# A change to a kernel

A Trainium2 kernel in Tile. Each change is traced through the code before it is run; then its result is given, and at the end why.

## The inputs

From the reference program:

~~~python
kernel_name = 'mk_adaln_d2_jaxref_r8_933be4'
~~~

The reference program's inputs, by name, type and shape:

~~~text
L0_attn_x: float32 [4, 1024, 128]
L0_attn_Wq: float32 [128, 128]
L0_attn_bq: float32 [128]
L0_attn_Wk: float32 [128, 128]
L0_attn_bk: float32 [128]
L0_attn_Wv: float32 [128, 128]
L0_attn_bv: float32 [128]
L0_attn_Wo: float32 [128, 128]
L0_attn_bo: float32 [128]
L0_ffn_gate_w: float32 [16, 128]
L0_ffn_gate_bias: float32 [16]
L0_ffn_w1: float32 [16, 64, 128]
L0_ffn_w2: float32 [16, 128, 64]
L0_ffn_w3: float32 [16, 64, 128]
L0_ffn_ws1: float32 [64, 128]
L0_ffn_ws2: float32 [128, 64]
L0_ffn_ws3: float32 [64, 128]
L0_c: float32 [4, 128]
L0_wmod: float32 [128, 768]
L1_attn_w_qkv: float32 [384, 128]
L1_attn_w_out: float32 [128, 128]
L1_ffn_wqkv: float32 [2, 128, 1536]
L1_ffn_q_scale: float32 [2, 64]
L1_ffn_k_scale: float32 [2, 64]
L1_ffn_wo: float32 [2, 512, 128]
L1_ffn_ln_g: float32 [2, 128]
L1_ffn_ln_b: float32 [2, 128]
L1_ffn_w1: float32 [2, 128, 682]
L1_ffn_b1: float32 [2, 682]
L1_ffn_w2: float32 [2, 341, 128]
L1_ffn_b2: float32 [2, 128]
L1_c: float32 [4, 128]
L1_wmod: float32 [128, 768]
~~~

## The kernel

This version passes the check below. Parts that the changes do not touch are left out, as marked.

~~~python
from contextlib import ExitStack
import numpy as np
import concourse.bass as bass
import concourse.tile as tile
from concourse import mybir
from concourse._compat import with_exitstack
from concourse.masks import make_identity
F32 = mybir.dt.float32
BF16 = mybir.dt.bfloat16
AF = mybir.ActivationFunctionType
ALU = mybir.AluOpType
AX = mybir.AxisListType
PSUM = bass.MemoryType.PSUM
P = 128
B, N, D = 4, 1024, 128
NT = N // P
BLK = 512
NB = N // BLK
NEG = -1.0e30
H0 = 16
E, INTER, TOPK, NG, TOPG = 16, 64, 4, 4, 2
PREFIX = 16
HEADS, DH, DEPTH = 8, 64, 2
# ... lines 24 to 29 stand in the diff
    for u in units:
        live.append(u)
        live = [x for x in live if next(x, u) is None]
    while live:
        live = [x for x in live if next(x, live) is None]
@with_exitstack
def adaln_blocks(ctx: ExitStack, tc: tile.TileContext, a: dict, out: bass.AP):
    nc = tc.nc
    pe, act, dve, pool = nc.tensor, nc.scalar, nc.vector, nc.gpsimd
    cp = ctx.enter_context(tc.tile_pool(name="const", bufs=1))
    res = ctx.enter_context(tc.tile_pool(name="res", bufs=1))
    def const(name, shape, dtype=F32):
        return cp.tile(shape, dtype, tag=name, name=name)
    def const0(name, shape):
        return c0.tile(shape, F32, tag=name, name=name)
    def bc(ap, shape):
        return ap.unsqueeze(len(ap.shape)).to_broadcast(shape)
    hp = ctx.enter_context(tc.tile_pool(name="hT", bufs=1))
    ctx0 = ctx.enter_context(ExitStack())
    c0 = ctx0.enter_context(tc.tile_pool(name="const0", bufs=1))
    xp = ctx0.enter_context(tc.tile_pool(name="xin", bufs=2))
    xin = []
    def load_x(b):
        t = xp.tile([P, NT, D], F32, tag="xin", name=f"xin{b}")
        nc.sync.dma_start(out=t, in_=a["x"][b * N : (b + 1) * N, :].rearrange("(t p) d -> p t d", p=P))
        xin.append(t)
    load_x(0)
    cT = const("cT", [P, 2, B])
    nc.scalar.dma_start(out=cT, in_=a["cT"])
    wmod = const0("wmod", [P, 2, 6 * D])
    nc.scalar.dma_start(out=wmod, in_=a["wmod"])
    wqv = const0("wqv", [P, 2, D])
    nc.scalar.dma_start(out=wqv, in_=a["wqv"])
    rows = const("rows", [P, R_END])
    nc.scalar.dma_start(out=rows, in_=a["rows"].partition_broadcast(P))
    cols = const("cols", [P, V_END])
# ... lines 66 to 82 stand in the diff
    pool.memset(ones, 1.0)
    eps = const("eps", [P, 1])
    pool.memset(eps, 1e-5)
    xT = [res.tile([P, N], F32, tag=f"xT{b}", name=f"xT{b}") for b in range(B)]
    mods = []
    with tc.tile_pool(name="modps", bufs=2, space=PSUM) as mp:
        sc = const("sc", [P, 2, B])
        act.activation(sc, cT, AF.Silu)
        for blk in range(2):
            ps = mp.tile([P, 6, B], F32, tag="mod", name=f"modps{blk}")
            for j in range(6):
                pe.matmul(ps[:, j, :], lhsT=wmod[:, blk, j * D : (j + 1) * D], rhs=sc[:, blk, :], start=True, stop=True)
            m = const(f"mod{blk}", [P, 6, B])
            dve.tensor_copy(m, ps)
            for j in (1, 4):
                dve.tensor_scalar(m[:, j, :], m[:, j, :], 1.0, None, ALU.add)
            for j in (2, 5):
                sgn = cp.tile([P, B], F32, tag=f"sgn{blk}{j}", name=f"sgn{blk}{j}")
                dve.tensor_scalar(sgn, m[:, j, :], 0.0, 2.0, ALU.is_ge, ALU.mult)
                mag = cp.tile([P, B], F32, tag=f"mag{blk}{j}", name=f"mag{blk}{j}")
                dve.tensor_scalar(mag, m[:, j, :], -1.0, None, ALU.mult)
                dve.tensor_tensor(mag, mag, m[:, j, :], ALU.max)
                dve.tensor_scalar(mag, mag, 0.25, None, ALU.max)
                dve.scalar_tensor_tensor(m[:, j, :], sgn, -1.0, mag, ALU.add, ALU.mult)
            mods.append(m)
    def layernorm(pp, wp, src, dst, scale, bias, name):
# ... lines 109 to 111 left out
        dve.tensor_tensor(xc, src, mean, ALU.subtract)
# ... lines 113 to 119 left out
        act.activation(sd, var[:, 0:4], AF.Sqrt, bias=eps)
# ... lines 121 to 128 left out
        act.activation(dst, xc, AF.Identity, bias=bias, scale=scale)
    def ln_all(src, jscale, jbias, m, pp, wp, name, before=None):
        hs = [hp.tile([P, N], F32, tag=f"hT{b}", name=f"{name}{b}") for b in range(B)]
# ... lines 132 to 141 left out
        return hs
    m = mods[0]
    with tc.tile_pool(name="p0", bufs=4, space=PSUM) as pp, tc.tile_pool(name="w0", bufs=3) as wp:
        def to_features(b, k):
            if k == 0 and b + 2 < B:
                load_x(b + 2)
            tp = pp.tile([P, BLK], F32, tag="tr", name=f"xtr_{b}_{k}")
            for i in range(4):
                pe.transpose(tp[:, i * P : (i + 1) * P], xin[b][:, 4 * k + i, :], ident)
            dve.tensor_copy(xT[b][:, k * BLK : (k + 1) * BLK], tp)
        hT = ln_all(xT, 1, 0, m, pp, wp, "h0", to_features)
# ... lines 153 to 160 left out
    w2 = const0("w2", [P, E // 2, D])
# ... lines 162 to 164 left out
    ws2 = const0("ws2", [INTER, D])
    nc.sync.dma_start(out=ws2, in_=a["ws2"])
    wqkv1 = const("wqkv1", [P, 3, D])
    nc.scalar.dma_start(out=wqkv1, in_=a["wqkv1"])
    wout1 = const("wout1", [P, D])
    nc.scalar.dma_start(out=wout1, in_=a["wout1"])
    tab = const("tab", [P, 2, NT, 2, DH])
    nc.sync.dma_start(out=tab, in_=a["tab"])
    wl = []
    for l in range(DEPTH):
        w = [const(f"wqkv_{l}", [P, 3, HEADS * DH]), const(f"wo_{l}", [P, 4, D]), const(f"w1_{l}", [P, 2 * HID]), const(f"w2_{l}", [P, 3, D])]
        nc.sync.dma_start(out=w[0], in_=a["wqkv"][l].rearrange("p (i c) -> p i c", i=3))
        nc.sync.dma_start(out=w[1], in_=a["wo"][l].rearrange("(c p) d -> p c d", p=P))
        nc.sync.dma_start(out=w[2], in_=a["mw1"][l])
# ... lines 179 to 191 stand in the diff
        tc.tile_pool(name="p1b", bufs=2, space=PSUM) as pmid,
        tc.tile_pool(name="p1c", bufs=2, space=PSUM) as pctx,
        tc.tile_pool(name="w1a", bufs=3) as wp,
    ):
        gabo = const("gabo", [P, B])
        dve.tensor_scalar(gabo, m[:, 2, :], cols[:, V_BO : V_BO + 1], None, ALU.mult)
        def linear(b, k, qT, cps):
            nm = f"{b}_{k}"
            ps = pqv.tile([P, 4, 2, D], F32, tag="qv", name=f"qv_{nm}")
            for i in range(4):
                t = 4 * k + i
                pe.matmul(ps[:, i, :, :], lhsT=hT[b][:, t * P : (t + 1) * P], rhs=wqv, start=True, stop=True)
            q = wp.tile([P, 4, D], F32, tag="q", name=f"q_{nm}")
            dve.tensor_tensor(q, ps[:, :, 0, :], rows[:, R_BQ : R_BQ + D].unsqueeze(1).to_broadcast([P, 4, D]), ALU.add)
            v = wp.tile([P, 4, D + 1], F32, tag="v", name=f"v_{nm}")
            pool.memset(v[:, :, D : D + 1], 1.0)
            dve.tensor_tensor(v[:, :, 0:D], ps[:, :, 1, :], rows[:, R_BV : R_BV + D].unsqueeze(1).to_broadcast([P, 4, D]), ALU.add)
            qg = q.rearrange("p i (h e) -> p (i h) e", e=8)
            red = wp.tile([P, 4 * H0], F32, tag="red", name=f"red_{nm}")
            dve.tensor_reduce(red, qg, AX.X, ALU.max)
            pool.tensor_tensor(qg, qg, bc(red, [P, 4 * H0, 8]), ALU.subtract)
            act.activation(q, q, AF.Exp)
            yield
            sm = wp.tile([P, 4 * H0], F32, tag="sm", name=f"sm_{nm}")
            dve.tensor_reduce(sm, qg, AX.X, ALU.add)
            dve.reciprocal(sm, sm)
            dve.scalar_tensor_tensor(qg, qg, s_attn, bc(sm, [P, 4 * H0, 8]), ALU.mult, ALU.mult)
            ek = wp.tile([P, 4, D], F32, tag="ek", name=f"ek_{nm}")
            act.activation(ek, q, AF.Exp)
            yield
            tp = pmid.tile([P, BLK], F32, tag="mid", name=f"qtr_{nm}")
            for i in range(4):
                pe.transpose(tp[:, i * P : (i + 1) * P], q[:, i, :], ident)
            act.copy(qT[:, k * BLK : (k + 1) * BLK], tp)
# ... lines 226 to 229 left out
            rs = wp.tile([P, 1], F32, tag="rs", name=f"rs_{b}")
# ... lines 231 to 235 left out
            tp = pmid.tile([P, BLK], F32, tag="mid", name=f"cxtr_{b}")
# ... lines 237 to 240 left out
            mps = pmid.tile([P, BLK], F32, tag="mid", name=f"mps_{b}")
# ... lines 242 to 247 left out
                ops = pmid.tile([P, BLK], F32, tag="mid", name=f"o0_{b}_{n}")
# ... lines 249 to 259 left out
    with tc.tile_pool(name="p2", bufs=4, space=PSUM) as pp, tc.tile_pool(name="w2a", bufs=3) as wp:
        hT = ln_all(xT, 4, 3, m, pp, wp, "h1")
    with (
        tc.tile_pool(name="p3", bufs=1, space=PSUM) as pgate,
        tc.tile_pool(name="p4", bufs=2, space=PSUM) as pp,
        tc.tile_pool(name="p4y", bufs=1, space=PSUM) as py,
        tc.tile_pool(name="w3", bufs=2) as wr,
        tc.tile_pool(name="w4", bufs=3) as wp,
    ):
# ... lines 269 to 284 left out
        def route(b):
# ... lines 286 to 294 left out
            kg = rank(gm, NG, triG, f"g{b}")
# ... lines 296 to 298 left out
            sg = sb.rearrange("p t (g e) -> p (t g) e", g=NG)
# ... lines 300 to 306 left out
        def experts(b, k, c, y):
            s = slice(k * BLK, (k + 1) * BLK)
            nm = f"{b}_{k}_{c}"
# ... lines 310 to 312 left out
            wb = ws13[:, 1, :] if shared else w3[:, c * P : (c + 1) * P]
            h1 = pp.tile([P, BLK], F32, tag="h1", name=f"h1_{nm}")
            pe.matmul(h1[:r], lhsT=wa, rhs=hT[b][:, s], start=True, stop=True)
            h3 = pp.tile([P, BLK], F32, tag="h3", name=f"h3_{nm}")
            pe.matmul(h3[:r], lhsT=wb, rhs=hT[b][:, s], start=True, stop=True)
            u = wp.tile([P, BLK], F32, tag="u", name=f"u_{nm}")
            act.activation(u[:r], h1[:r], AF.Silu)
            g = wp.tile([P, BLK], F32, tag="g", name=f"g_{nm}")
            dve.tensor_tensor(g[:r], u[:r], h3[:r], ALU.mult)
            if not shared:
                ce = wp.tile([P, 4, 2, INTER], F32, tag="ce", name=f"ce_{nm}")
                w = combs[b][:, 4 * k : 4 * k + 4, 2 * c : 2 * c + 2]
                pool.tensor_copy(ce, bc(w, [P, 4, 2, INTER]))
                cw = pp.tile([P, BLK], F32, tag="cw", name=f"cw_{nm}")
                for i in range(4):
                    pe.transpose(cw[:, i * P : (i + 1) * P], ce[:, i, :, :].rearrange("p j e -> p (j e)"), ident)
                dve.tensor_tensor(g, g, cw, ALU.mult)
            yield
            pe.matmul(y, lhsT=ws2 if shared else w2[:, c, :], rhs=g[:r], start=(c == 0), stop=shared)
            if shared:
                dve.scalar_tensor_tensor(xT[b][:, s], y, m[:, 5, b : b + 1], xT[b][:, s], ALU.mult, ALU.add)
        def expert_units():
            route(0)
            for b in range(B):
                for k in range(NB):
                    if k == NB - 1 and b + 1 < B:
                        route(b + 1)
                    y = py.tile([P, BLK], F32, tag="y", name=f"y_{b}_{k}")
                    for c in range(E // 2 + 1):
                        yield experts(b, k, c, y)
        staggered(expert_units())
    ctx0.close()
    m = mods[1]
# ... lines 346 to 472 stand in the diff
        h = wp.tile([P, N], F32, tag="hs", name=f"hs_{nm}")
        pool.memset(h[64:128, 0:1], 0.0)
        dve.tensor_copy(h[0:64, :], yT[b][0:64, :])
        dve.tensor_copy(h[64:128, 1:N], yT[b][64:128, 0 : N - 1])
        return h
    for l in range(DEPTH):
        wqkv, wo, w1l, w2l = wl[l]
        with (
            tc.tile_pool(name=f"p8s{l}", bufs=3, space=PSUM) as pscore,
            tc.tile_pool(name=f"p8m{l}", bufs=5, space=PSUM) as pmid,
            tc.tile_pool(name=f"w8t{l}", bufs=1) as wt,
            tc.tile_pool(name=f"w8r{l}", bufs=6) as ring,
            tc.tile_pool(name=f"w8{l}", bufs=2) as wp,
        ):
            ab = wt.tile([P, 2, NT, 2, DH], F32, tag="ab", name=f"ab_{l}")
            qk0 = R_QK + l * 2 * DH
            f = "p t w e -> p t (w e)"
            pool.tensor_tensor(
                ab[:, 0].rearrange(f), tab[:, 0].rearrange(f), rows[:, qk0 : qk0 + 2 * DH].unsqueeze(1).to_broadcast([P, NT, 2 * DH]), ALU.mult
            )
            for w in range(2):
                for half in range(2):
                    to, of = slice(32 * half, 32 * half + 32), qk0 + w * DH + 32 - 32 * half
                    pool.tensor_tensor(
                        ab[:, 1, :, w, to], tab[:, 1, :, w, to], rows[:, of : of + 32].unsqueeze(1).to_broadcast([P, NT, 32]), ALU.mult
                    )
            kept = {}
            def project(b, t, w, hs):
                nt = f"{l}_{b}_{t}_{w}"
                ps = pmid.tile([P, BLK], F32, tag="mid", name=f"qk_{nt}")
                pe.matmul(ps, lhsT=hs[:, t * P : (t + 1) * P], rhs=wqkv[:, w, :], start=True, stop=True)
# ... lines 504 to 507 left out
                dve.tensor_reduce(rn, sq, AX.X, ALU.add)
                dve.tensor_scalar(rn, rn, 1.0e-24, None, ALU.max)
                act.activation(rn, rn, AF.Sqrt)
                dve.reciprocal(rn, rn)
                qn = wp.tile([P, HEADS, DH], F32, tag="qn", name=f"qn_{nt}", bufs=4)
                dve.tensor_tensor(qn, ph, bc(rn, [P, HEADS, DH]), ALU.mult)
                rb = wp.tile([P, HEADS, DH], F32, tag="rb", name=f"rb_{nt}", bufs=3)
                for half in range(2):
                    to, of = slice(32 * half, 32 * half + 32), slice(32 - 32 * half, 64 - 32 * half)
                    sin = ab[:, 1, t, w, to].unsqueeze(1).to_broadcast([P, HEADS, 32])
                    pool.tensor_tensor(rb[:, :, to], qn[:, :, of], sin, ALU.mult)
                dve.tensor_tensor(qn, qn, ab[:, 0, t, w, :].unsqueeze(1).to_broadcast([P, HEADS, DH]), ALU.mult)
                qf, rf = qn.rearrange("p h e -> p (h e)"), rb.rearrange("p h e -> p (h e)")
                pool.tensor_tensor(qf, qf, rf, ALU.add)
                yield
                yield
                tp = pmid.tile([P, BLK], F32, tag="mid", name=f"qktr_{nt}")
                for i in range(4):
                    pe.transpose(tp[:, i * P : (i + 1) * P], qf[:, i * P : (i + 1) * P], ident)
                o = ring.tile([P, 4, P], F32, tag=f"qk{w}", name=f"qkT_{nt}")
                act.copy(o.rearrange("p i q -> p (i q)"), tp)
                kept[b, t, w] = o
            def values(b, t, hs):
                nt = f"{l}_{b}_{t}"
                ps = pmid.tile([P, BLK], F32, tag="mid", name=f"v_{nt}")
                pe.matmul(ps, lhsT=hs[:, t * P : (t + 1) * P], rhs=wqkv[:, 2, :], start=True, stop=True)
                v = ring.tile([P, HEADS, DH + 1], F32, tag="v", name=f"vs_{nt}")
                pool.memset(v[:, :, DH : DH + 1], 1.0)
                act.copy(v[:, :, 0:DH], ps.rearrange("p (h e) -> p h e", e=DH))
                ve = ring.tile([P, HEADS, DH + 1], F32, tag="ve", name=f"ve_{nt}")
                pool.tensor_copy(ve[0:64], v[0:64])
                if t == 0:
                    pool.memset(ve[64:128], 0.0)
                else:
                    pool.tensor_copy(ve[64:128], kept[b, t - 1, "v"][64:128])
                kept[b, t, "v"], kept[b, t, "ve"] = v, ve
                yield
            def attend(b, t, j):
                nt = f"{l}_{b}_{t}_{j}"
# ... lines 547 to 553 stand in the diff
                    pe.matmul(S[0:64, h, 0:64], lhsT=q[rw, h, 0:64], rhs=k[rw, h, 0:64], start=False, stop=last and t == 0)
                    if t > 0:
                        kb = kept[b, t - 1, 1]
                        pe.matmul(S[0:64, h, 64:128], lhsT=q[rw, h, 0:64], rhs=kb[rw, h, 64:128], start=False, stop=last)
                    pe.matmul(S[64:128, h, :], lhsT=q[rw, h, 64:128], rhs=k[rw, h, :], start=False, stop=last)
                nmx = wp.tile([P, 4], F32, tag="nmx", name=f"nmx_{nt}", bufs=4)
                dve.tensor_reduce(nmx, S, AX.X, ALU.max)
                dve.tensor_scalar(nmx, nmx, -8.0, None, ALU.mult)
                pr = wp.tile([P, 4, P], F32, tag="pr", name=f"pr_{nt}", bufs=3)
                for h in range(4):
                    act.activation(pr[:, h, :], S[:, h, :], AF.Exp, bias=nmx[:, h : h + 1], scale=8.0)
                yield
                yield
                tp = pmid.tile([P, BLK], F32, tag="mid", name=f"ptr_{nt}")
                for h in range(4):
                    pe.transpose(tp[:, h * P : (h + 1) * P], pr[:, h, :], ident)
                pt = wp.tile([P, 4, P], F32, tag="pt", name=f"pt_{nt}", bufs=3)
                dve.tensor_copy(pt.rearrange("p h q -> p (h q)"), tp)
                yield
                yield
                o = pmid.tile([P, BLK], F32, tag="mid", name=f"o_{nt}")
                o = o[:, 0 : 4 * (DH + 1)].rearrange("p (h e) -> p h e", e=DH + 1)
                for h in range(4):
                    for half, vv in ((0, kept[b, t, "ve"]), (1, kept[b, t, "v"])):
                        qs = slice(64 * half, 64 * half + 64)
                        pe.matmul(o[qs, h, :], lhsT=pt[:, h, qs], rhs=vv[:, 2 * h + j, :], start=True, stop=True)
                rs = wp.tile([P, 4, 1], F32, tag="rs", name=f"rs_{nt}", bufs=4)
                dve.reciprocal(rs, o[:, :, DH : DH + 1])
                if j == 0:
                    kept[b, t, "o"] = wp.tile([P, 4, 2, DH], F32, tag="on", name=f"on_{nt}", bufs=3)
                on = kept[b, t, "o"]
                dve.tensor_tensor(on[:, :, j, :], o[:, :, 0:DH], rs.to_broadcast([P, 4, DH]), ALU.mult)
# ... lines 586 to 588 left out
                tp = pmid.tile([P, BLK], F32, tag="mid", name=f"otr_{nt}")
                for i in range(4):
                    pe.transpose(tp[:, i * P : (i + 1) * P], on[:, i, :, :].rearrange("p j e -> p (j e)"), ident)
                i = t % 4
                if i == 0:
                    kept[b, "os"] = wp.tile([P, 4, BLK], F32, tag="os", name=f"os_{nt}")
                os = kept[b, "os"]
# ... lines 596 to 600 left out
                yp = pmid.tile([P, BLK], F32, tag="mid", name=f"yp_{nt}")
# ... lines 602 to 604 left out
            def local_units():
                ahead = 3
                hs = None
                for n in range(B * NT + ahead):
                    b, t = divmod(n, NT)
                    if b < B:
                        if t == 0:
                            hs = shifted(wp, b, f"a{l}_{b}")
# ... lines 613 to 620 left out
        with (
            tc.tile_pool(name=f"p9l{l}", bufs=2, space=PSUM) as pp,
            tc.tile_pool(name=f"p9{l}", bufs=2, space=PSUM) as pag,
            tc.tile_pool(name=f"w9h{l}", bufs=1) as whn,
            tc.tile_pool(name=f"w9{l}", bufs=3) as wp,
        ):
            hn = [whn.tile([P, N], F32, tag=f"hn{b}", name=f"hn{l}_{b}") for b in range(B)]
            def norm_units():
                for b in range(B):
                    hs = shifted(wp, b, f"m{l}_{b}")
# ... lines 631 to 634 left out
            def mlp(b, k, j, r, y):
                s = slice(k * BLK, (k + 1) * BLK)
                nm = f"{l}_{b}_{k}_{j}"
                ap = pag.tile([P, BLK], F32, tag="a", name=f"a_{nm}")
                pe.matmul(ap[:r], lhsT=w1l[:, j * P : j * P + r], rhs=hn[b][:, s], start=True, stop=True)
                gp = pag.tile([P, BLK], F32, tag="g", name=f"gm_{nm}")
                pe.matmul(gp[:r], lhsT=w1l[:, HID + j * P : HID + j * P + r], rhs=hn[b][:, s], start=True, stop=True)
                ba, bg = V_B1 + 6 * l + j, V_B1 + 6 * l + 3 + j
                g = wp.tile([P, BLK], F32, tag="ge", name=f"ge_{nm}")
                act.activation(g[:r], gp[:r], AF.Gelu, bias=cols[:r, bg : bg + 1])
                u = wp.tile([P, BLK], F32, tag="um", name=f"um_{nm}")
                dve.scalar_tensor_tensor(u[:r], ap[:r], cols[:r, ba : ba + 1], g[:r], ALU.add, ALU.mult)
                yield
                pe.matmul(y, lhsT=w2l[:r, j, :], rhs=u[:r], start=(j == 0), stop=(j == 2))
                if j == 2:
                    dve.scalar_tensor_tensor(yT[b][:, s], y, cols[:, V_B2 + l : V_B2 + l + 1], yT[b][:, s], ALU.add, ALU.add)
            def mlp_units():
                for b in range(B):
                    for k in range(NB):
                        y = pag.tile([P, BLK], F32, tag="y", name=f"ym{l}_{b}_{k}")
# ... lines 655 to 658 left out
    with tc.tile_pool(name="p10", bufs=4, space=PSUM) as pp, tc.tile_pool(name="w10", bufs=3) as wp:
        for b in range(B):
            for k in range(NB):
                s = slice(k * BLK, (k + 1) * BLK)
                dve.scalar_tensor_tensor(xT[b][:, s], yT[b][:, s], m[:, 5, b : b + 1], xT[b][:, s], ALU.mult, ALU.add)
                tp = pp.tile([P, BLK], F32, tag="tr", name=f"otr_{b}_{k}")
                for i in range(4):
                    pe.transpose(tp[:, i * P : (i + 1) * P], xT[b][:, k * BLK + i * P : k * BLK + (i + 1) * P], ident)
                o = wp.tile([P, 4, D], F32, tag="o", name=f"out_{b}_{k}")
                act.copy(o.rearrange("p t d -> p (t d)"), tp)
                r0 = b * N + k * BLK
                nc.sync.dma_start(out=out[r0 : r0 + BLK, :].rearrange("(t p) d -> p t d", p=P), in_=o)
def _masks():
    p = np.arange(P)[:, None]
    s = np.arange(P)[None, :]
# ... lines 674 to 691 stand in the diff
    return np.concatenate(parts)[None, :].astype(np.float32)
def _rotary():
    f = np.float32
    half = np.arange(0, DH, 2, dtype=f)
    inv = (f(1.0) / f(10000.0) ** (half / f(DH))).astype(f)
    t = np.arange(N, dtype=f)
    fr = t[:, None] * inv[None, :]
    fr = np.concatenate([fr, fr], -1)
    base = ((half + f(0.4 * DH)) / f(1.4 * DH)).astype(f)
    power = ((t - f(N // 2)) / f(32.0)).astype(f)
    scale = base[None, :] ** power[:, None]
    scale = np.concatenate([scale, scale], -1)
    sign = np.concatenate([-np.ones(DH // 2, f), np.ones(DH // 2, f)])
    cos, sin = np.cos(fr), np.sin(fr) * sign
    tab = np.stack([np.stack([cos * scale, cos / scale], 1), np.stack([sin * scale, sin / scale], 1)])
    return np.ascontiguousarray(tab.reshape(2, NT, P, 2, DH).transpose(2, 0, 1, 3, 4)).astype(f)
def _layout(i):
    c = np.ascontiguousarray
    z = np.zeros
    b1 = z((DEPTH, 2, 3 * P), np.float32)
    b1[:, :, :HID] = i["L1_ffn_b1"].reshape(DEPTH, 2, HID)
    cols = np.concatenate(
        [
            i["L0_attn_bo"].reshape(1, D),
# ... lines 716 to 720 left out
    ).T
    rows = np.concatenate(
        [
# ... lines 724 to 726 left out
            np.stack([i["L1_ffn_q_scale"], i["L1_ffn_k_scale"]], 1).reshape(-1),
        ]
    )[None, :]
    return {
        "x": c(i["L0_attn_x"].reshape(B * N, D)),
        "cT": c(np.stack([i["L0_c"].T, i["L1_c"].T], 1)),
        "wmod": c(np.stack([i["L0_wmod"], i["L1_wmod"]], 1)),
        "wqv": c(np.stack([i["L0_attn_Wq"], i["L0_attn_Wv"]], 1)),
        "wo0": c(i["L0_attn_Wo"]),
        "rows": c(rows),
        "cols": c(cols),
        "wgate": c(i["L0_ffn_gate_w"].T),
        "w1": c(i["L0_ffn_w1"].reshape(E * INTER, D).T),
        "w3": c(i["L0_ffn_w3"].reshape(E * INTER, D).T),
        "w2": c(i["L0_ffn_w2"].transpose(0, 2, 1).reshape(E * INTER, D)),
        "ws13": c(np.stack([i["L0_ffn_ws1"].T, i["L0_ffn_ws3"].T], 1)),
        "ws2": c(i["L0_ffn_ws2"].T),
        "wqkv1": c(i["L1_attn_w_qkv"].T.reshape(D, 3, D)),
        "wout1": c(i["L1_attn_w_out"].T),
        "wqkv": c(i["L1_ffn_wqkv"]),
        "wo": c(i["L1_ffn_wo"]),
# ... lines 748 to 753 stand in the diff
    }
def kernel(**inputs):
    import concourse.bacc as bacc
    from concourse.bass_utils import run_bass_kernel_spmd
    arrays = _layout({k: np.asarray(v) for k, v in inputs.items()})
    nc = bacc.Bacc("TRN2", target_bir_lowering=False, num_devices=1)
    aps = {
        k: nc.dram_tensor(f"in_{k}", list(v.shape), mybir.dt.from_np(v.dtype), kind="ExternalInput").ap() for k, v in arrays.items()
    }
    out = nc.dram_tensor("out_0", [B * N, D], F32, kind="ExternalOutput").ap()
    with tile.TileContext(nc) as tc:
        adaln_blocks(tc, aps, out)
    r = run_bass_kernel_spmd(nc, [{f"in_{k}": v for k, v in arrays.items()}], core_ids=[0])
    return r.results[0]["out_0"].reshape(B, N, D)
~~~

## The check

Each version is built for the chip and then run in the instruction-level simulator with its race detector on. The run must end, and the outputs must be finite and agree with the reference within bounds. A version can fail by a data race, a semaphore race, a deadlock, NaN or inf, wrong values, a read of memory that it has not written, or a refusal by the build. The simulator fills memory that was never written with NaN and refuses most reads of bytes that still belong to an earlier tile. Tile gives a tile its slot at its first write; tiles of one tag take their slots in the order in which the code first writes them, while other ready work may be reordered; a deadlock over slots is found when the kernel is built.

## Change 1, to the kernel above

~~~diff
--- before.py
+++ after.py
@@ -24,6 +24,7 @@
 HID = 341
 CH = (128, 128, 85)
 V_BO, V_LG, V_LB, V_B1, V_B2, V_END = 0, 1, 3, 5, 17, 19
+C1_END = 1360
 R_BQ, R_BV, R_GB, R_QK, R_END = 0, 128, 256, 272, 272 + 2 * 2 * DH
 def staggered(units):
     live = []
@@ -66,17 +67,14 @@
     nc.scalar.dma_start(out=cols, in_=a["cols"])
     wo0 = const0("wo0", [P, D])
     nc.scalar.dma_start(out=wo0, in_=a["wo0"])
-    hm = const("hm", [P, H0 + 4 + 2 * H0])
+    hm = const("hm", [P, H0 + 4])
     nc.scalar.dma_start(out=hm, in_=a["headmask"])
     hm16, hm4 = hm[:, 0:H0], hm[:, H0 : H0 + 4]
-    vgm = hm[:, H0 + 4 :].rearrange("p (g h) -> p g h", g=2)
     load_x(1)
     ident = const("ident", [P, P])
     make_identity(nc, ident)
     identb = const("identb", [P, P], BF16)
     dve.tensor_copy(identb, ident)
-    rep = const("rep", [PREFIX, P])
-    dve.tensor_copy(rep.rearrange("p (h g) -> p h g", h=8), ident[0:PREFIX, 0:PREFIX].unsqueeze(1).to_broadcast([PREFIX, 8, PREFIX]))
     avg = const("avg", [P, P])
     pool.memset(avg, 1.0 / D)
     ones = const("ones", [P, P])
@@ -179,13 +177,22 @@
         for j, r in enumerate(CH):
             nc.sync.dma_start(out=w[3][:r, j, :], in_=a["mw2"][l][j * P : j * P + r, :])
         wl.append(w)
-    mk = const("masks", [P, 4, P], BF16)
-    mkg = const("maskg", [P, PREFIX], BF16)
+    mk = const("masks", [P, 2, P], BF16)
+    hx = const("hx", [P, 96])
+    nc.sync.dma_start(out=hx, in_=a["hx"])
+    cb1 = const("cb1", [P, C1_END], BF16)
     with tc.tile_pool(name="mkp", bufs=1) as wp:
-        mk32 = wp.tile([P, 4 * P + PREFIX], F32, tag="mk32", name="mk32")
+        mk32 = wp.tile([P, 2 * P], F32, tag="mk32", name="mk32")
         nc.sync.dma_start(out=mk32, in_=a["masks"])
-        dve.tensor_copy(mk.rearrange("p i k -> p (i k)"), mk32[:, 0 : 4 * P])
-        dve.tensor_copy(mkg, mk32[:, 4 * P :])
+        dve.tensor_copy(mk.rearrange("p i k -> p (i k)"), mk32)
+        c32 = wp.tile([P, C1_END], F32, tag="c32", name="c32")
+        nc.sync.dma_start(out=c32, in_=a["cb1"])
+        dve.tensor_copy(cb1, c32)
+    mks = cb1[:, 0:224].rearrange("p (v k) -> p v k", v=2)
+    rk, eh, mt = cb1[:, 224:352], cb1[:, 352:480], cb1[:, 480:576]
+    mt0 = cb1[:, 576:960].rearrange("p (c k) -> p c k", c=4)
+    eg = cb1[:, 960:1216].rearrange("p (g k) -> p g k", g=2)
+    rg, mg = cb1[:, 1216:1344], cb1[:, 1344:1360]
     s_attn = float((8.0**0.5) ** -0.25)
     with (
         tc.tile_pool(name="p1a", bufs=2, space=PSUM) as pqv,
@@ -346,127 +353,172 @@
     with tc.tile_pool(name="p5", bufs=4, space=PSUM) as pp, tc.tile_pool(name="w5", bufs=3) as wp:
         hT = ln_all(xT, 1, 0, m, pp, wp, "h2")
     scale1 = float(1.0 / np.sqrt(np.float32(8.0)))
+    KB = 32
+    W3 = 3 * KB
+    NC = N // KB
     with (
-        tc.tile_pool(name="p6s", bufs=3, space=PSUM) as pscore,
-        tc.tile_pool(name="p6o", bufs=1, space=PSUM) as pone,
-        tc.tile_pool(name="p6m", bufs=3, space=PSUM) as pmid,
+        tc.tile_pool(name="p6s", bufs=4, space=PSUM) as pS,
+        tc.tile_pool(name="p6t", bufs=2, space=PSUM) as pT,
+        tc.tile_pool(name="p6o", bufs=1, space=PSUM) as pO,
+        tc.tile_pool(name="p6m", bufs=1, space=PSUM) as pM,
         tc.tile_pool(name="w6b", bufs=2) as wb,
-        tc.tile_pool(name="w6k", bufs=4) as wk,
-        tc.tile_pool(name="w6", bufs=2) as wp,
+        tc.tile_pool(name="w6", bufs=3) as wp,
     ):
-        for b in range(B):
-            k_prev = v_prev = None
+        hm32, hm64 = hx[:, 0:32], hx[:, 32:96]
+        def attend1(b):
+            q1 = wb.tile([P, N], F32, tag="q", name=f"q1_{b}")
+            kt = wb.tile([P, N], F32, tag="k", name=f"k1_{b}", bufs=1)
+            kx = wb.tile([P, NC, 4, KB], F32, tag="kx", name=f"kx_{b}")
+            kg = wb.tile([P, H0, PREFIX], F32, tag="kg", name=f"kg_{b}")
+            nmt = wb.tile([P, N + 2 * KB], BF16, tag="nmt", name=f"nmt_{b}")
+            pool.memset(nmt[:, N:], 0.0)
             for k in range(NB):
                 s = slice(k * BLK, (k + 1) * BLK)
-                nm = f"{b}_{k}"
-                qp = pmid.tile([P, BLK], F32, tag="mid", name=f"q1_{nm}")
+                qp = pM.tile([P, BLK], F32, tag="mid", name=f"qp_{b}_{k}")
                 pe.matmul(qp, lhsT=wqkv1[:, 0, :], rhs=hT[b][:, s], start=True, stop=True)
-                q = wb.tile([P, 5, BLK], F32, tag="q", name=f"q1s_{nm}")
-                act.copy(q[:, 4, :], qp)
+                act.activation(q1[:, s], qp, AF.Copy, scale=scale1)
+                kp = pM.tile([P, BLK], F32, tag="mid", name=f"kp_{b}_{k}")
+                pe.matmul(kp, lhsT=wqkv1[:, 1, :], rhs=hT[b][:, s], start=True, stop=True)
+                dve.tensor_copy(kt[:, s], kp)
                 for i in range(4):
-                    if i % 2:
-                        act.activation(q[:, i, :], qp, AF.Copy, scale=hm4[:, i : i + 1])
-                    else:
-                        dve.tensor_scalar(q[:, i, :], qp, hm4[:, i : i + 1], None, ALU.mult)
-                kp = pmid.tile([P, BLK], F32, tag="mid", name=f"k1_{nm}")
-                pe.matmul(kp, lhsT=wqkv1[:, 1, :], rhs=hT[b][:, s], start=True, stop=True)
-                kt = wb.tile([P, BLK], F32, tag="k", name=f"k1s_{nm}", bufs=3)
-                dve.tensor_copy(kt, kp)
+                    c0 = 16 * k + 4 * i
+                    pool.tensor_tensor(
+                        kx[:, c0 : c0 + 4],
+                        kt[:, c0 * KB : (c0 + 4) * KB].rearrange("p (c k) -> p c k", k=KB).unsqueeze(2).to_broadcast([P, 4, 4, KB]),
+                        hm4.unsqueeze(1).unsqueeze(3).to_broadcast([P, 4, 4, KB]),
+                        ALU.mult,
+                    )
                 if k == 0:
-                    kgl = wb.tile([P, H0, PREFIX], F32, tag="kg", name=f"kg_{b}")
                     pool.tensor_tensor(
-                        kgl, kt[:, 0:PREFIX].unsqueeze(1).to_broadcast([P, H0, PREFIX]), bc(hm16, [P, H0, PREFIX]), ALU.mult
+                        kg, kt[:, 0:PREFIX].unsqueeze(1).to_broadcast([P, H0, PREFIX]), bc(hm16, [P, H0, PREFIX]), ALU.mult
                     )
-                oT = pone.tile([P, BLK], F32, tag="oT", name=f"oT_{nm}")
-                for i in range(4):
-                    t = 4 * k + i
-                    nt = f"{b}_{t}"
-                    ts = slice(i * P, (i + 1) * P)
-                    vp = pmid.tile([P, BLK], F32, tag="mid", name=f"v1_{nt}")
-                    pe.matmul(vp[:, 0:D], lhsT=hT[b][:, t * P : (t + 1) * P], rhs=wqkv1[:, 2, :], start=True, stop=True)
-                    v = wk.tile([P, H0, 9], F32, tag="v", name=f"v1s_{nt}")
-                    pool.memset(v[:, :, 8:9], 1.0)
-                    act.copy(v[:, :, 0:8], vp[:, 0:D].rearrange("p (h e) -> p h e", e=8))
-                    ve = wk.tile([P, H0, 9], F32, tag="ve", name=f"ve1_{nt}")
-                    pool.tensor_copy(ve[0:64], v[0:64])
-                    if t == 0:
-                        pool.memset(ve[64:128], 0.0)
-                    else:
-                        pool.tensor_copy(ve[64:128], v_prev[64:128])
-                    if t == 0:
-                        gp = pmid.tile([P, BLK], F32, tag="mid", name=f"vg_{b}")
-                        pe.matmul(gp[:, 0 : H0 * 9], lhsT=rep, rhs=v[0:PREFIX].rearrange("p h e -> p (h e)"), start=True, stop=True)
-                        vg = wb.tile([P, 2, H0, 9], F32, tag="vg", name=f"vgs_{b}")
-                        for g in range(2):
-                            dve.tensor_tensor(
-                                vg[:, g], gp[:, 0 : H0 * 9].rearrange("p (h e) -> p h e", e=9), bc(vgm[:, g, :], [P, H0, 9]), ALU.mult
-                            )
-                    sg = pone.tile([P, H0, PREFIX], F32, tag="sg", name=f"sg_{nt}")
-                    sgf = sg.rearrange("p h g -> p (h g)")
-                    if t == 0:
-                        pe.matmul(sg, lhsT=identb, rhs=mkg.unsqueeze(1).to_broadcast([P, H0, PREFIX]), start=True, stop=False)
-                    pe.matmul(sgf, lhsT=q[:, 4, ts], rhs=kgl.rearrange("p h g -> p (h g)"), start=(t > 0), stop=True)
-                    mx = wp.tile([P, H0], F32, tag="mx", name=f"mx_{nt}")
-                    mg = wp.tile([P, H0], F32, tag="mg", name=f"mg_{nt}")
-                    dve.tensor_reduce(mg, sg, AX.X, ALU.max)
-                    sl = []
+            vp = pM.tile([P, D], F32, tag="mid", name=f"vgp_{b}")
+            hr = wb.tile([P, 8, PREFIX], F32, tag="hrg", name=f"hrg_{b}")
+            pool.tensor_copy(hr, hT[b][:, 0:PREFIX].unsqueeze(1).to_broadcast([P, 8, PREFIX]))
+            pe.matmul(vp, lhsT=hr.rearrange("p h k -> p (h k)"), rhs=wqkv1[:, 2, :], start=True, stop=True)
+            vg = wb.tile([P, 2, 64], F32, tag="vg", name=f"vg_{b}")
+            dve.tensor_tensor(vg, vp.rearrange("p (g c) -> p g c", g=2), hm64.unsqueeze(1).to_broadcast([P, 2, 64]), ALU.mult)
+            vbs, pts, pgs = {}, {}, {}
+            def values(t):
+                hr = wp.tile([P, 4, 4, KB], F32, tag="hr", name=f"hr_{b}_{t}")
+                pool.tensor_copy(hr, hT[b][:, t * P : (t + 1) * P].rearrange("p (c k) -> p c k", k=KB).unsqueeze(2).to_broadcast([P, 4, 4, KB]))
+                vp = pM.tile([P, 4, D], F32, tag="mid", name=f"vp_{b}_{t}")
+                for c in range(4):
+                    pe.matmul(vp[:, c, :], lhsT=hr[:, c].rearrange("p h k -> p (h k)"), rhs=wqkv1[:, 2, :], start=True, stop=True)
+                v = wp.tile([P, 16, 32], F32, tag="vb", name=f"vb_{b}_{t}", bufs=4)
+                dve.tensor_tensor(v, vp.rearrange("p c (j e) -> p (c j) e", e=32), hm32.unsqueeze(1).to_broadcast([P, 16, 32]), ALU.mult)
+                vbs[t] = v
+            def maxima(t):
+                nt = f"{b}_{t}"
+                S = [pS.tile([P, 4, W3 + PREFIX], F32, tag="s", name=f"s_{nt}_{j}") for j in range(4)]
+                for j in range(4):
+                    pe.matmul(S[j], lhsT=identb, rhs=mks[:, min(t, 1), :].unsqueeze(1).to_broadcast([P, 4, W3 + PREFIX]), start=True, stop=False)
+                for a in range(4):
+                    i = 4 * t + a
+                    lo = max(0, 2 - i)
                     for j in range(4):
                         rw = slice(32 * j, 32 * j + 32)
-                        S = pscore.tile([P, 4, P], F32, tag="s", name=f"s_{nt}_{j}")
-                        msk = mk[:, 0 if t == 0 else 1, :].unsqueeze(1).to_broadcast([P, 4, P])
-                        pe.matmul(S, lhsT=identb, rhs=msk, start=True, stop=False)
-                        for h in range(4):
-                            qe, qo = q[rw, h, i * P : i * P + 64], q[rw, h, i * P + 64 : (i + 1) * P]
-                            last = h == 3
-                            pe.matmul(S[0:64, h, 0:64], lhsT=qe, rhs=kt[rw, i * P : i * P + 64], start=False, stop=last and t == 0)
-                            if t > 0:
-                                kb, at = (kt, i * P - 64) if i else (k_prev, BLK - 64)
-                                pe.matmul(S[0:64, h, 64:128], lhsT=qe, rhs=kb[rw, at : at + 64], start=False, stop=last)
-                            pe.matmul(S[64:128, h, :], lhsT=qo, rhs=kt[rw, ts], start=False, stop=last)
-                        dve.tensor_reduce(mx[:, 4 * j : 4 * j + 4], S, AX.X, ALU.max)
-                        hs = slice(4 * j, 4 * j + 4)
-                        dve.tensor_tensor(mx[:, hs], mx[:, hs], mg[:, hs], ALU.max)
-                        nmx = wp.tile([P, 4], F32, tag="nmx", name=f"nmx_{nt}_{j}", bufs=4)
-                        dve.tensor_scalar(nmx, mx[:, hs], -scale1, None, ALU.mult)
-                        pr = wp.tile([P, 4, P], F32, tag="pr", name=f"pr_{nt}_{j}", bufs=4)
-                        for h in range(4):
-                            act.activation(pr[:, h, :], S[:, h, :], AF.Exp, bias=nmx[:, h : h + 1], scale=scale1)
-                        tp = pmid.tile([P, BLK], F32, tag="mid", name=f"ptr_{nt}_{j}")
-                        for h in range(4):
-                            pe.transpose(tp[:, h * P : (h + 1) * P], pr[:, h, :], ident)
-                        pt = wp.tile([P, 4, P], F32, tag="pt", name=f"pt_{nt}_{j}", bufs=5)
-                        dve.tensor_copy(pt.rearrange("p h q -> p (h q)"), tp)
-                        sl.append(pt)
-                    pg = wp.tile([P, H0, PREFIX], F32, tag="pg", name=f"pg_{nt}")
-                    dve.tensor_tensor(pg, sg, bc(mx, [P, H0, PREFIX]), ALU.subtract)
-                    act.activation(pg, pg, AF.Exp, scale=scale1)
-                    tp = pmid.tile([P, BLK], F32, tag="mid", name=f"pgtr_{nt}")
+                        o = S[j][32 * a : 32 * a + 32, :, lo * KB : W3].rearrange("p h (c k) -> p h c k", k=KB)
+                        pe.matmul(
+                            o,
+                            lhsT=q1[rw, i * KB : (i + 1) * KB],
+                            rhs=kx[rw, i - 2 + lo : i + 1].rearrange("p c h k -> p h c k"),
+                            start=False,
+                            stop=False,
+                        )
+                for j in range(4):
+                    rw = slice(32 * j, 32 * j + 32)
+                    pe.matmul(S[j][:, :, W3:], lhsT=q1[rw, t * P : (t + 1) * P], rhs=kg[rw, 4 * j : 4 * j + 4, :], start=False, stop=True)
+                mx = wp.tile([P, H0], F32, tag="mx", name=f"mx_{nt}")
+                for j in range(4):
+                    dve.tensor_reduce(mx[:, 4 * j : 4 * j + 4], S[j], AX.X, ALU.max, negate=True)
+                nm = wp.tile([P, 4, 2, H0], BF16, tag="nm", name=f"nm_{nt}")
+                mxb = mx.unsqueeze(1).to_broadcast([P, 4, H0])
+                dve.tensor_copy(nm[:, :, 0, :], mxb)
+                dve.tensor_tensor(nm[:, :, 1, :], mxb, nm[:, :, 0, :], ALU.subtract)
+                tp = pM.tile([P, P], BF16, tag="mid", name=f"nmtr_{nt}")
+                pe.transpose(tp, nm.rearrange("p r l h -> p (r l h)"), identb)
+                act.copy(nmt[:, t * P : (t + 1) * P], tp)
+            def weights(t):
+                nt = f"{b}_{t}"
+                for jp in (0, 2):
+                    T = {}
+                    for j in (jp, jp + 1):
+                        rw = slice(32 * j, 32 * j + 32)
+                        T[j] = pT.tile([P, 4, W3], F32, tag="t", name=f"t_{nt}_{j}")
+                        if t == 0:
+                            m0 = mt0[rw]
+                        else:
+                            m0 = mt[rw].unsqueeze(1).to_broadcast([32, 4, W3])
+                        pe.matmul(T[j], lhsT=rk[rw], rhs=m0, start=True, stop=False)
+                    for j in (jp, jp + 1):
+                        rw = slice(32 * j, 32 * j + 32)
+                        win = nmt[rw, t * P : t * P + W3]
+                        win = bass.AP(tensor=win.tensor, offset=win.offset, ap=[win.ap[0], [KB, 4], [1, W3]])
+                        pe.matmul(T[j], lhsT=eh[rw], rhs=win, start=False, stop=False)
+                    for c in range(4):
+                        q0 = (4 * t + c) * KB
+                        w = min(W3, N - q0)
+                        for j in (jp, jp + 1):
+                            rw = slice(32 * j, 32 * j + 32)
+                            pe.matmul(T[j][:, c, 0:w], lhsT=kx[rw, 4 * t + c].rearrange("p h k -> p (h k)"), rhs=q1[rw, q0 : q0 + w], start=False, stop=(c == 3))
+                    for j in (jp, jp + 1):
+                        pt = wp.tile([P, 4, W3], F32, tag="pt", name=f"pt_{nt}_{j}", bufs=16)
+                        act.activation(pt, T[j], AF.Exp)
+                        pts[t, j] = pt
+            def prefix(k):
+                s = slice(k * BLK, (k + 1) * BLK)
+                for g in range(2):
+                    G = pT.tile([P, BLK], F32, tag="t", name=f"g_{b}_{k}_{g}")
+                    pe.matmul(G, lhsT=kg[:, 8 * g : 8 * g + 8, :].rearrange("p h k -> p (h k)"), rhs=q1[:, s], start=True, stop=False)
+                    pe.matmul(G, lhsT=eg[0:32, g, :], rhs=nmt[0:32, s], start=False, stop=(k > 0))
+                    if k == 0:
+                        pe.matmul(G[:, 0:PREFIX], lhsT=rg[0:PREFIX], rhs=mg[0:PREFIX], start=False, stop=True)
+                    pg = wp.tile([P, BLK], F32, tag="pg", name=f"pg_{b}_{k}_{g}", bufs=4)
+                    act.activation(pg, G, AF.Exp)
+                    pgs[k, g] = pg
+            def outputs(m, os):
+                HB = 256
+                O = pO.tile([P, 2, HB], F32, tag="o", name=f"o_{b}_{m}")
+                at = (m % 2) * HB
+                for x in range(2):
                     for g in range(2):
-                        pe.transpose(tp[:, g * P : (g + 1) * P], pg[:, 8 * g : 8 * g + 8, :].rearrange("p h g -> p (h g)"), ident)
-                    pgT = wp.tile([P, 2, P], F32, tag="pgT", name=f"pgT_{nt}")
-                    act.copy(pgT.rearrange("p g q -> p (g q)"), tp[:, 0 : 2 * P])
-                    o = pmid.tile([P, BLK], F32, tag="mid", name=f"o1_{nt}")
-                    o = o[:, 0 : H0 * 9]
-                    for g in range(2):
-                        pe.matmul(o, lhsT=pgT[:, g, :], rhs=vg[:, g].rearrange("p h e -> p (h e)"), start=(g == 0), stop=False)
-                    for h in range(H0):
-                        hc = slice(9 * h, 9 * h + 9)
-                        for half, vv in ((0, ve), (1, v)):
-                            qs = slice(64 * half, 64 * half + 64)
-                            pe.matmul(o[qs, hc], lhsT=sl[h // 4][:, h % 4, qs], rhs=vv[:, h, :], start=False, stop=(h == H0 - 1))
-                    ov = o.rearrange("p (h e) -> p h e", e=9)
-                    rs = wp.tile([P, H0, 1], F32, tag="rs", name=f"rs1_{nt}")
-                    dve.reciprocal(rs, ov[:, :, 8:9])
-                    on = wp.tile([P, H0, 8], F32, tag="on", name=f"on_{nt}")
-                    dve.tensor_tensor(on, ov[:, :, 0:8], rs.to_broadcast([P, H0, 8]), ALU.mult)
-                    pe.transpose(oT[:, ts], on.rearrange("p h e -> p (h e)"), ident)
-                    v_prev = v
-                k_prev = kt
-                os = wb.tile([P, BLK], F32, tag="os", name=f"os_{nm}")
-                act.copy(os, oT)
-                yp = pmid.tile([P, BLK], F32, tag="mid", name=f"y1_{nm}")
-                pe.matmul(yp, lhsT=wout1, rhs=os, start=True, stop=True)
-                dve.scalar_tensor_tensor(xT[b][:, s], yp, m[:, 2, b : b + 1], xT[b][:, s], ALU.mult, ALU.add)
+                        pe.matmul(O[64 * g : 64 * g + 64, x, :], lhsT=hm64 if x else vg[:, g, :], rhs=pgs[m // 2, g][:, at : at + HB], start=(x == 0), stop=False, skip_group_check=True)
+                cs = [c for c in range(8 * m - 2, 8 * m + 8) if c >= 0]
+                for c in cs:
+                    lo, hi = max(c * KB, m * HB), min(c * KB + W3, (m + 1) * HB)
+                    for x in range(2):
+                        for j in range(4):
+                            pe.matmul(
+                                O[32 * j : 32 * j + 32, x, lo - m * HB : hi - m * HB],
+                                lhsT=hm32 if x else vbs[c // 4][:, 4 * (c % 4) + j, :],
+                                rhs=pts[c // 4, j][:, c % 4, lo - c * KB : hi - c * KB],
+                                start=False,
+                                stop=(c == cs[-1]),
+                                skip_group_check=True,
+                            )
+                rs = wp.tile([P, HB], F32, tag="rs", name=f"rs_{b}_{m}", bufs=2)
+                dve.reciprocal(rs, O[:, 1, :])
+                dve.tensor_tensor(os[:, at : at + HB], O[:, 0, :], rs, ALU.mult)
+            maxima(0)
+            os = None
+            for t in range(NT):
+                if t + 1 < NT:
+                    maxima(t + 1)
+                values(t)
+                weights(t)
+                if t % 4 == 3:
+                    prefix(t // 4)
+                    os = wb.tile([P, BLK], F32, tag="os", name=f"os_{b}_{t}")
+                    k = t // 4
+                    outputs(2 * k, os)
+                    outputs(2 * k + 1, os)
+                    s = slice(k * BLK, (k + 1) * BLK)
+                    yp = pM.tile([P, BLK], F32, tag="mid", name=f"y1_{b}_{k}")
+                    pe.matmul(yp, lhsT=wout1, rhs=os, start=True, stop=True)
+                    dve.scalar_tensor_tensor(xT[b][:, s], yp, m[:, 2, b : b + 1], xT[b][:, s], ALU.mult, ALU.add)
+        for b in range(B):
+            attend1(b)
     with tc.tile_pool(name="p7", bufs=4, space=PSUM) as pp, tc.tile_pool(name="w7", bufs=3) as wp:
         yT = ln_all(xT, 4, 3, m, pp, wp, "h3")
     def shifted(wp, b, nm):
@@ -547,7 +599,7 @@
                 rw = slice(64 * j, 64 * j + 64)
                 q, k = kept[b, t, 0], kept[b, t, 1]
                 S = pscore.tile([P, 4, P], F32, tag="s", name=f"s_{nt}")
-                msk = mk[:, 2 if t == 0 else 3, :].unsqueeze(1).to_broadcast([P, 4, P])
+                msk = mk[:, 0 if t == 0 else 1, :].unsqueeze(1).to_broadcast([P, 4, P])
                 pe.matmul(S, lhsT=identb, rhs=msk, start=True, stop=False)
                 for h in range(4):
                     last = h == 3
@@ -674,18 +726,44 @@
     even = np.where(s < 64, s, s - 128)
     key = np.where(p < 64, even, s)
     out = []
-    for lo, width in ((PREFIX, 63), (0, 64)):
-        for first in (True, False):
-            ok = (p >= key) & (p - key <= width)
-            if first:
-                ok &= key >= lo
-            out.append(np.where(ok, 0.0, NEG))
-    out.append(np.where(np.arange(PREFIX)[None, :] <= p, 0.0, NEG))
+    for first in (True, False):
+        ok = (p >= key) & (p - key <= 64)
+        if first:
+            ok &= key >= 0
+        out.append(np.where(ok, 0.0, NEG))
     return np.concatenate(out, 1).astype(np.float32)
+def _window_consts():
+    p = np.arange(P)[:, None]
+    c = np.arange(P)[None, :]
+    out = []
+    for first in (True, False):
+        s = np.arange(96)[None, :]
+        d = p % 32 + 64 - s
+        ok = (d >= 0) & (d < 64)
+        if first:
+            ok &= p - d >= PREFIX
+        out.append(np.where(ok, 0.0, NEG))
+        g = np.arange(PREFIX)[None, :]
+        out.append(np.where((g <= p) | (not first), 0.0, NEG))
+    out.append(p % 32 == c % 32)
+    out.append(p % 16 == 4 * (p // 32) + c // 32)
+    w = np.arange(96)[None, :]
+    d = w - p % 32
+    ok = (d >= 0) & (d < 64)
+    out.append(np.where(ok, 0.0, NEG))
+    for i in range(4):
+        out.append(np.where(ok & (32 * i + p % 32 >= PREFIX), 0.0, NEG))
+    for g in range(2):
+        out.append((p < 32) & (p % 16 == 8 * g + c // 16))
+    out.append(p == c % 16)
+    out.append(np.where(np.arange(PREFIX)[None, :] >= p, 0.0, NEG))
+    return np.concatenate([x.astype(np.float32) for x in out], 1)
+def _own_head():
+    p = np.arange(P)[:, None]
+    return np.concatenate([p // n == np.arange(w)[None, :] // 8 for n, w in ((32, 32), (16, 64))], 1).astype(np.float32)
 def _head_masks():
     p = np.arange(P)[:, None]
-    h = np.arange(H0)[None, :]
-    parts = [p // 8 == h, (p // 8) % 4 == np.arange(4)[None, :], h == p // 16, h == 8 + p // 16]
+    parts = [p // 8 == np.arange(H0)[None, :], (p // 8) % 4 == np.arange(4)[None, :]]
     return np.concatenate(parts, 1).astype(np.float32)
 def _tri():
     parts = [(np.arange(n)[None, :] < np.arange(n)[:, None]).reshape(-1) for n in (E, NG)]
@@ -748,6 +826,8 @@
         "mw1": c(i["L1_ffn_w1"]),
         "mw2": c(i["L1_ffn_w2"]),
         "masks": _masks(),
+        "cb1": _window_consts(),
+        "hx": _own_head(),
         "headmask": _head_masks(),
         "tri": _tri(),
         "tab": _rotary(),
~~~

### Trace

1. The hunks in order.
 - `C1_END = 1360`.
 - `hm` shrinks to 20 columns; `vgm` and `rep` go.
 - `mk` becomes two masks; new `hx`, `cb1` and the views `mks`, `rk`, `eh`, `mt`, `mt0`, `eg`, `rg`, `mg`; staging tile `c32`.
 - Layer-1 attention is rewritten as `attend1`, with PSUM tags "s" (4 bufs), "t" (2), "o" (1), "mid" (1) and SBUF tags including "vb" (4), "pt" (16), "pg" (4).
 - The `mk` index in `attend` changes from 2/3 to 0/1.
 - Host builders `_masks`, `_window_consts`, `_own_head`, `_head_masks` change, and two layout entries are added.

2. Constant widths. `_window_consts` emits 96+16+96+16 = 224, then 128, 128, 96, 4*96 = 384, 2*128 = 256, 128, 16. The running ends are 224, 352, 480, 576, 960, 1216, 1344, 1360, which match every slice of `cb1`. `_own_head` gives 32+64 = 96, matching `hx`. `hm` is 16+4 = 20. `_masks` now gives 256 columns, matching `mk32`, and its order (first, then later) matches `0 if t == 0 else 1`.

3. PSUM budget. "s" is 4*112*4 = 1792 bytes, one bank, four slots. "t" takes two banks, "o" is 2*256*4 = 2048 bytes, one bank, and "mid" one bank. The sum is 8 of 8 banks, so the space fits.

4. `maxima`, by hand. For t=0, a=0: i=0, lo=2, `kx[rw, 0:1]`, output columns 64..95. For a=2: lo=0, `kx[rw, 0:3]`, all 96 columns. For t=7, a=3: i=31, `kx[rw, 29:32]`, the last chunk. The query/key distance is p%32+64-s, as the mask has it, and columns not reached at t=0 keep the NEG mask. The identity matmul with `start=True` covers 128 partitions and 448 columns first, so the later `start=False` products add, as the Trainium skill says of a set written-bit.

5. Could `weights(t)` read `nmt` unwritten? The window AP reaches t*128 + 96 + 95. At t=0 that is column 191, belonging to tile 1, and `maxima(t + 1)` stands before `weights(t)`. At t=7 it reaches column 1087, inside N+64 = 1088, and `pool.memset(nmt[:, N:], 0.0)` wrote the tail. No unwritten read here.

6. The transposed maxima: `tp` is BF16, the input `nm` is BF16, and the Trainium skill states that a transpose writes the input dtype to PSUM. The count is even (128) with unit step, so the pairs of half-words are whole. Row order r, l, h gives p%16 = head, and `eh` picks both the high and low part. Numerically this is consistent, since the same rounded maximum enters both numerator and denominator.

7. Lifetimes of "pt". Each `weights(t)` makes four tiles, `pt = wp.tile([P, 4, W3], ..., bufs=16)`, so 16 slots hold exactly four values of t. Who reads them last? `outputs(m)` uses `cs = [c for c in range(8 * m - 2, 8 * m + 8) if c >= 0]` and `pts[c // 4, j]`.
 - m=0: chunks 0..7, tiles 0, 1.
 - m=1: chunks 6..15, tiles 1, 2, 3.
 - m=2: chunks 14..23, tiles 3, 4, 5.
 - m=3: chunks 22..31, tiles 5, 6, 7.

 For m=2, c=14: lo = max(448, 512) = 512 and hi = min(544, 768) = 544, so the read of `pts[3, j]` is real, for all four j.

8. When do these run? `outputs(0)` and `outputs(1)` run at t=3. Their end frees tiles 0, 1, 2: 12 slots. Tile 3 keeps its four slots until `outputs(2)`, which the code reaches only at t=7. `weights(4)`, `(5)`, `(6)` take the 12. `weights(7)` needs four more, and the only four still to be released are tile 3's.

9. Is that merely a wait that reordering lifts? `outputs(2)` does not itself need tile 7. Its first matmul into `O` is `rhs=pgs[m // 2, g][:, at : at + HB], start=(x == 0)`, with m//2 = 1. So it needs `pgs[1, 0]` and `pgs[1, 1]`, made by `prefix(1)`. The chunk matmuls follow it into the same bytes of `O`, so they cannot come ahead of it.

10. `prefix(1)` writes `G = pT.tile([P, BLK], F32, tag="t", ...)`, sharing two slots with `T`. First writes of tag "t" go in code order: t_7_0, t_7_1, t_7_2, t_7_3, then g_1_0. T 7_0 and T 7_1 occupy both slots, and each is released only after `act.activation(pt, T[j], AF.Exp)`. That activation is the first write of pt 7_0, which has no slot.

11. The ring closes. pt 7_0 waits for tile 3's "pt" release; that waits for the last reads in `outputs(2)`; those wait for `pgs[1, *]`; that waits for G's "t" slot, behind t_7_0; and t_7_0 waits for the exp into pt 7_0. No scheduling freedom remains, since every edge is a data dependency, a slot release or the tag's own order.

12. "vb" has four slots with the same reach: values(7) needs tile 3's slot, read in `outputs(2)`. Alone this could be resolved by reordering, because `outputs(2)` needs neither vb 7 nor "mid". It is a secondary pressure, not an independent ring.

13. Could the build stop earlier on space? The new SBUF pools come to roughly 105 KiB (kx 32, pt 24, q 8, vb 8, pg 8 and smaller), beside about 75 KiB of constants, xT and hT. That is well below 208 KiB. The operands of the new instructions show no GpSimd access to PSUM: `values` and `vg` use `dve`, and the pool copies read `hT`, `kt`, `hm`. Whether the builder accepts `negate=True`, the hand-built AP and `skip_group_check` cannot be settled from the printed lines.

14. Weighing: masks, indices and the `nmt` order hold. The slot ring at b=0, t=7 is certain on every order of the ready work and is met while the kernel is being scheduled, before any value is computed. The forecast is a deadlock over the "pt" and "t" slots; the remaining doubt is a refusal of an unseen operand form.

Verdict before the run: it deadlocks (chance of passing: 4 in 100).

### Result

The version deadlocked.

~~~text
DeadlockException: Deadlock detected!
Tile nmt_2_4727 (needed by I-4728, InstMemset from kernel.py::374) is waiting for a slot of tag 'nmt' of pool 'w6b' (bufs=2); all of that tag's slots are held by nmt_0_2585, nmt_1_3656.
Tile hrg_3_5822 (needed by I-5823, InstTensorCopy from kernel.py::397) is waiting for a slot of tag 'hrg' of pool 'w6b' (bufs=2); all of that tag's slots are held by hrg_1_3680, hrg_2_4751.
Tile s_1_1_0_3724 (needed by I-3728, InstMatmult from kernel.py::415) is waiting for a slot of tag 's' of pool 'p6s' (bufs=4); all of that tag's slots are held by s_1_0_0_3685, s_1_0_1_3686, s_1_0_2_3687, s_1_0_3_3688.
Tile vb_0_7_3424 (needed by I-3425, InstTensorTensor from kernel.py::409) is waiting for a slot of tag 'vb' of pool 'w6' (bufs=4); all of that tag's slots are held by vb_0_3_2951, vb_0_4_3211, vb_0_5_3295, vb_0_6_3379.
Tile hr_1_3_4015 (needed by I-4016, InstTensorCopy from kernel.py::404) is waiting for a slot of tag 'hr' of pool 'w6' (bufs=3); all of that tag's slots are held by hr_1_0_3763, hr_1_1_3847, hr_1_2_3931.
Tile t_0_7_2_3444 (needed by I-3445, InstMatmult from kernel.py::453) is waiting for a slot of tag 't' of pool 'p6t' (bufs=2); all of that tag's slots are held by t_0_7_0_3426, t_0_7_1_3428.
Tile pt_0_7_0_3440 (needed by I-3441, InstActivation from kernel.py::467) is waiting for a slot of tag 'pt' of pool 'w6' (bufs=16); all of that tag's slots are held by pt_0_3_0_2967, pt_0_3_1_2969, pt_0_3_2_2985, pt_0_3_3_2987, pt_0_4_0_3227, pt_0_4_1_3229, pt_0_4_2_3245, pt_0_4_3_3247, pt_0_5_0_3311, pt_0_5_1_3313, pt_0_5_2_3329, pt_0_5_3_3331, pt_0_6_0_3395, pt_0_6_1_3397, pt_0_6_2_3413, pt_0_6_3_3415.
If the tiles on a line above must be live at the same time, raise bufs= for their tag or give some of them another tag.
  line 844, in kernel: with tile.TileContext(nc) as tc:
~~~

## Trying a fix

Steps 7 to 11 found it: pt_0_7_0 waits while pt_0_3_0 to pt_0_6_3 hold all 16 slots, and t_0_7_0 and t_0_7_1 block `prefix(1)`. Five key tiles overlap, so "pt" needs 20; "vb", step 12, needs 5.

~~~diff
--- before.py
+++ after.py
@@ -406,5 +406,5 @@
                 for c in range(4):
                     pe.matmul(vp[:, c, :], lhsT=hr[:, c].rearrange("p h k -> p (h k)"), rhs=wqkv1[:, 2, :], start=True, stop=True)
-                v = wp.tile([P, 16, 32], F32, tag="vb", name=f"vb_{b}_{t}", bufs=4)
+                v = wp.tile([P, 16, 32], F32, tag="vb", name=f"vb_{b}_{t}", bufs=5)
                 dve.tensor_tensor(v, vp.rearrange("p c (j e) -> p (c j) e", e=32), hm32.unsqueeze(1).to_broadcast([P, 16, 32]), ALU.mult)
                 vbs[t] = v
@@ -464,5 +464,5 @@
                             pe.matmul(T[j][:, c, 0:w], lhsT=kx[rw, 4 * t + c].rearrange("p h k -> p (h k)"), rhs=q1[rw, q0 : q0 + w], start=False, stop=(c == 3))
                     for j in (jp, jp + 1):
-                        pt = wp.tile([P, 4, W3], F32, tag="pt", name=f"pt_{nt}_{j}", bufs=16)
+                        pt = wp.tile([P, 4, W3], F32, tag="pt", name=f"pt_{nt}_{j}", bufs=20)
                         act.activation(pt, T[j], AF.Exp)
                         pts[t, j] = pt
~~~

Tiles 3 to 7 then fit together, so `weights(7)` frees both "t" slots, `prefix(1)` runs, and `outputs(2)` releases tile 3. Every other tag can be served in code order. Four more "pt" tiles of 1536 bytes and one "vb" tile of 2048 add 8 KiB to roughly 180 KiB, below 208 KiB. The message came after tracing, so the operand forms were accepted there; values and races, which the deadlock hid, remain the risk. Chance of passing: 85 in 100.

The patched version passed the check.

The run confirms that the patch cures the deadlock, though the patched version was not run on a chip. The hunks raise only `bufs`, so they add no order. It gives up 8 KiB per partition. The two hunks were tested together, so neither is proven alone. "needs 20" and "needs 5" are counts in code order: by hand, 19 slots would leave one "t" slot for `G`. "roughly 180 KiB" leans on left-out lines. Calling `prefix(1)` before `weights(7)` is another place, not run.

## Why change 1 failed

The rule comes from the message and the code: when every slot of its tag is held, a tile's first write waits until an earlier tile of the tag gives up a slot, and that needs the earlier tile's last use. Before the change, each t wrote its four "pt" tiles and read them in the same pass, with `bufs=5`, so no tile waited for a batch of later values of t.

On a chip. The build stops while the instructions are being ordered, so no program exists and nothing reaches a chip.

The trace in hindsight. The forecast was right, and steps 7 to 11 decided it. One clause of step 8 is false: tile 3's four slots are not the only ones still to be released. All 16 are held, and tile 4 (chunks 16 to 19) is also read for the last time in `outputs(2)`. The ring is unchanged, because none of the 16 is freed before `outputs(2)`.

Step 12's second shortage is real in the message; its view that this alone could be resolved by reordering is not run, since the patched version has `bufs=5` there. Step 13's total leaned on left-out lines. The patched version settles its doubt over `negate=True`, the hand-built AP and `skip_group_check`: the build takes all three.

To carry over. When a loop batches its consumers, count against `bufs` the earlier tiles that the next batch still reads plus the tiles written since then and before that batch, and check whether the consumer's own inputs queue on a tag behind the blocked producer.
